# A change to a kernel

A Trainium2 kernel in Tile. Each change is traced through the code before it is run; then its result is given, and at the end why.

## The reference

~~~python
import numpy as np
import jax
import jax.numpy as jnp
def _softmax(x, axis=-1):
    return jax.nn.softmax(x, axis=axis)
def _gelu(x):
    return jax.nn.gelu(x, approximate=True)
def _silu(x):
    return jax.nn.silu(x)
def _sigmoid(x):
    return jax.nn.sigmoid(x)
def _layernorm(x, axis=-1, eps=1e-05):
    m = jnp.mean(x, axis=axis, keepdims=True)
    v = jnp.var(x, axis=axis, keepdims=True)
    return (x - m) / jnp.sqrt(v + eps)
def _scatter_add(tgt, idx, src, axis=0):
    return tgt.at[idx].add(src)
def _segment_sum(src, seg, n):
    return jax.ops.segment_sum(src, seg, n)
kernel_name = 'mk_gnn_resnorm_d1_gnn_r8_b32963'
def setup_inputs(seed: int=0):
    np.random.seed(seed)
    _w = jnp.asarray
    def _rec_inputs():
        import jax
        import jax.numpy as jnp
        _gk = jax.random.key(seed)
        x = -0.000202 + 1 * jax.random.normal(jax.random.fold_in(_gk, 1), (6250, 128), jnp.float32)
        src = jax.random.randint(jax.random.fold_in(_gk, 2), (100000,), 0, 6250, jnp.int32)
        dst = jax.random.randint(jax.random.fold_in(_gk, 3), (100000,), 0, 6250, jnp.int32)
        _o = jnp.argsort(dst, stable=True)
        src = src[_o]
        dst = dst[_o]
        edge_attr_4 = 0.000714719 + 1.00021 * jax.random.normal(jax.random.fold_in(_gk, 11), (100000, 4), jnp.float32)
        return (x, src, dst, edge_attr_4)
    x, src, dst, edge_attr_4 = _rec_inputs()
    def _L0_gnn_setup():
        import jax, jax.numpy as jnp
        import numpy as np
        N = 6250
        E = 100000
        H = 128
        ED = 4
        def layer_norm(x, g, b, eps=1e-05):
            mu = jnp.mean(x, axis=-1, keepdims=True)
            var = jnp.mean(jnp.square(x - mu), axis=-1, keepdims=True)
            return (x - mu) * jax.lax.rsqrt(var + eps) * g + b
        key = jax.random.key(seed)
        ks = jax.random.split(key, 12)
        def lin(k, fan_in, fan_out):
            bound = 1.0 / np.sqrt(fan_in)
            kw, kb = jax.random.split(k)
            W = jax.random.uniform(kw, (fan_in, fan_out), minval=-bound, maxval=bound, dtype=jnp.float32)
            b = jax.random.uniform(kb, (fan_out,), minval=-bound, maxval=bound, dtype=jnp.float32)
            return (W, b)
        node_features = jax.random.normal(ks[0], (N, H), dtype=jnp.float32)
        edge_index = jax.random.randint(ks[1], (2, E), 0, N, dtype=jnp.int32)
        edge_features = jax.random.normal(ks[2], (E, ED), dtype=jnp.float32)
        mW1, mb1 = lin(ks[3], 2 * H + ED, H)
        mW2, mb2 = lin(ks[4], H, H)
        uW1, ub1 = lin(ks[5], 2 * H, H)
        uW2, ub2 = lin(ks[6], H, H)
        ln_g = jnp.ones((H,), dtype=jnp.float32)
        ln_b = jnp.zeros((H,), dtype=jnp.float32)
        return {'node_features': node_features, 'edge_features': edge_features, 'mW1': mW1, 'mb1': mb1, 'mW2': mW2, 'mb2': mb2, 'uW1': uW1, 'ub1': ub1, 'uW2': uW2, 'ub2': ub2, 'ln_g': ln_g, 'ln_b': ln_b, 'edge_index': edge_index}
    _L0_gnn_all = _L0_gnn_setup()
    _L0_gnn_in = {k: v for k, v in _L0_gnn_all.items() if k in ('mW1', 'mb1', 'mW2', 'mb2', 'uW1', 'ub1', 'uW2', 'ub2', 'ln_g', 'ln_b')}
    del _L0_gnn_all
    return {'x': x, 'src': src, 'dst': dst, 'edge_attr_4': edge_attr_4, 'L0_gnn_mW1': _L0_gnn_in['mW1'], 'L0_gnn_mb1': _L0_gnn_in['mb1'], 'L0_gnn_mW2': _L0_gnn_in['mW2'], 'L0_gnn_mb2': _L0_gnn_in['mb2'], 'L0_gnn_uW1': _L0_gnn_in['uW1'], 'L0_gnn_ub1': _L0_gnn_in['ub1'], 'L0_gnn_uW2': _L0_gnn_in['uW2'], 'L0_gnn_ub2': _L0_gnn_in['ub2'], 'L0_gnn_ln_g': _L0_gnn_in['ln_g'], 'L0_gnn_ln_b': _L0_gnn_in['ln_b']}
def reference(x, src, dst, edge_attr_4, L0_gnn_mW1, L0_gnn_mb1, L0_gnn_mW2, L0_gnn_mb2, L0_gnn_uW1, L0_gnn_ub1, L0_gnn_uW2, L0_gnn_ub2, L0_gnn_ln_g, L0_gnn_ln_b):
    import jax
    import jax.numpy as jnp
    def _L0_gnn_ref(node_features, edge_features, mW1, mb1, mW2, mb2, uW1, ub1, uW2, ub2, ln_g, ln_b, edge_index):
        import jax, jax.numpy as jnp
        import numpy as np
        N = 6250
        E = 100000
        H = 128
        ED = 4
        def layer_norm(x, g, b, eps=1e-05):
            mu = jnp.mean(x, axis=-1, keepdims=True)
            var = jnp.mean(jnp.square(x - mu), axis=-1, keepdims=True)
            return (x - mu) * jax.lax.rsqrt(var + eps) * g + b
        src = edge_index[0]
        dst = edge_index[1]
        msg_in = jnp.concatenate([node_features[src], node_features[dst], edge_features], axis=1)
        h = jax.nn.silu(msg_in @ mW1 + mb1)
        messages = h @ mW2 + mb2
        aggregated = jax.ops.segment_sum(messages, dst, num_segments=N)
        upd_in = jnp.concatenate([node_features, aggregated], axis=1)
        u = jax.nn.silu(upd_in @ uW1 + ub1)
        updated = u @ uW2 + ub2
        return layer_norm(node_features + updated, ln_g, ln_b)
    edge_index = jnp.stack([src, dst])
    x = _layernorm(x + _L0_gnn_ref(x, edge_attr_4, L0_gnn_mW1, L0_gnn_mb1, L0_gnn_mW2, L0_gnn_mb2, L0_gnn_uW1, L0_gnn_ub1, L0_gnn_uW2, L0_gnn_ub2, L0_gnn_ln_g, L0_gnn_ln_b, edge_index), axis=-1)
    return x
~~~

## The kernel

This version passes the check below. Parts that the changes do not touch are left out, as marked.

~~~python
from contextlib import ExitStack
from bisect import bisect_right
from math import ceil, floor, prod, sqrt
import concourse.bass as bass
import concourse.tile as tile
from concourse import mybir
from concourse.masks import make_identity
from concourse._compat import with_exitstack
F32 = mybir.dt.float32
I32 = mybir.dt.int32
F16 = mybir.dt.float16
BF16 = mybir.dt.bfloat16
# ... lines 13 to 18 left out
P = 128
EPS = 1e-5
IN_RANGE = "indices of nodes, which the reference takes to be in range"
# ... lines 22 to 40 left out
):
    nc = tc.nc
    N, H = x.shape
    E, ED = edge_attr.shape
    assert H == P and mW1.shape[0] == 2 * H + ED
    NT = -(-N // P)
    NP = NT * P
    G = 8
    GE = G * P
    NG = -(-E // GE)
    assert NG <= P
    W = 80
# ... lines 53 to 57 left out
    KA = 9 * ED
# ... lines 59 to 61 left out
    LEAD = 3
# ... lines 63 to 67 left out
    NC = 10
    EC = E // NC
    EQ = 80
    EJ = EC // EQ
# ... lines 72 to 74 left out
    assert NG % RB == 0 and EC * NC == E and EJ * EQ == EC and SQ * SK == NG * G
    BN = 4
    batches = [(BN * k, BN) for k in range(NT // BN - 1)]
    rest_t = NT - BN * len(batches)
    batches += [(NT - rest_t, rest_t - 2), (NT - 2, 2)]
    NB = len(batches)
    last = [G * k + G for k in range(NB - 2)] + [NG - 4, NG - 1]
    assert rest_t == 5 and last[NB - 3] == NG - 10
    Q0, QD, QN = 18, 8, 20
    firsts = [Q0 + QD * q for q in range(QN // 2)]
    by_sort = {k + u: 2 * q + u for q, k in enumerate(firsts) for u in range(2)}
    listed = [g for g in range(NG) if g not in by_sort]
    GR = 4
    C = GE // GR
    GT = C // P
    R = QN * GR
    RS = -(-R // 32) * 32
    SORTED = 8
    S0 = 96
    HB = GE // 2
    QB = GE // GR
    SPAN = QD - 2
    shares = (0.3, 0.3, 0.4, 0.25, 0.375, 0.375, 0.35, 0.3, 0.35, 0.35, 0.35, 0.3)
    assert len(shares) == 2 * SPAN and abs(sum(shares) - GR) < 1e-6
    load_at, match_at, pick_at = (9, 8, 6, 5), (8, 7, 5, 4), (8, 6, 5, 3)
    part_at, turn_at = (7, 6, 4, 3), (4, 3, 1, 0)
    ROWS, ATTR = 7, 8
    SLACK = 400.0
    AC = NT // 4
    LISTS = 3
    assert RS <= P and W <= S0 and S0 + G * ED == P and listed[RAW] == RAW
    def turn_of(g):
        return listed.index(g)
    def stage_of(g):
        return next((j for j, l in enumerate(listed) if l >= g), len(listed))
    def pair_stage(k):
        return turn_of(k - 1)
    def b_stage(k):
        return stage_of(G * k - G // 2) - ROWS - 1
    def made_for(g):
        stage = pair_stage(g - by_sort[g] % 2) - ROWS if g in by_sort else turn_of(g) - LEAD - 2
        return max(k for k in range(NB) if k < 2 or b_stage(k) < stage)
    def end_of(k):
        return min(sum(n for _, n in batches[: k + 1]) * P, N)
    assert all(end_of(made_for(g)) >= min(N, g * GE * N // E + W + 60) for g in range(NG))
    def ahead(g, n):
        i = listed.index(g) + n
        return listed[i] if i < len(listed) else NG
    def window(b, quarter):
        def edge(node, sign):
            q = node * GE / N
            return q + sign * (sqrt(16 * max(q - q * q / GE, 0.0) + SLACK) + 1.5)
        lo = max(floor(edge(b * P, -1)), quarter * QB)
        hi = min(ceil(edge(min(b * P + P - 1, N - 1), 1)) + 1, quarter * QB + QB)
        return lo, hi
    consts = ctx.enter_context(tc.tile_pool(name="consts", bufs=1))
    dram = ctx.enter_context(tc.tile_pool(name="dram", bufs=1, space=DRAM))
    def groups(n, g):
        return [(i, min(g, n - i)) for i in range(0, n, g)]
    def tiles_of(g):
        return min(G, TI - g * G)
    def batch_of(g):
        return next(k for k in range(NB) if g <= last[k])
    def bcast(name, row):
        t = consts.tile([P, H], F32, name=name)
        nc.sync.dma_start(t, row.rearrange("(o f) -> o f", o=1).to_broadcast([P, H]))
        return t
    work_at, product_at = [0], [None]
    def counted(ins, to, share=1.0):
        work_at.append(work_at[-1] + share * max(P, prod(to.shape[1:])))
        product_at.append(ins)
    def matmul(to, *operands, share=1.0, **flags):
        counted(nc.tensor.matmul(to, *operands, **flags), to, share)
    def transpose(to, *operands):
        counted(nc.tensor.transpose(to, *operands), to)
    edges = ExitStack()
# ... lines 151 to 158 left out
    first = start.enter_context(tc.tile_pool(name="first", bufs=1, side="right"))
    GH = G // 2
# ... lines 161 to 172 left out
    w1 = consts.tile([P, 2, H], F32, name="w1")
# ... lines 174 to 196 left out
    ident = consts.tile([P, P], F32, name="ident")
# ... lines 198 to 202 left out
    src_i = consts.tile([P, NG, G], I32, name="src_i")
# ... lines 204 to 211 left out
    sd = dram.tile([4, QN * GE], F16, name="sd")
    xt_d = dram.tile([NB, P, BN * P], F32, name="xt_d")
    near_d = dram.tile([NG, GE], F16, name="near_d")
    ea_d = dram.tile([3 * ED, NG * GE], BF16, name="ea_d")
# ... lines 216 to 235 left out
    nc.gpsimd.iota(
        floor_i[:, 1:-1], pattern=[[BN * P, NG // G], [0, G]], base=0, channel_multiplier=0
    )
    nc.gpsimd.iota(
        ceil_i, pattern=[[BN * P, NB + 1], [0, G]], base=BN * P - W, channel_multiplier=0
    )
    pos_i = first.tile([R, C], I32, name="pos_i")
    nc.gpsimd.iota(pos_i, pattern=[[P, C]], base=0, channel_multiplier=P * C)
    for g in range(1, RAW):
        fetch(g)
    b1 = bcast("b1", mb1)
    dst_l = first.tile([P, GE], I32, name="dst_l")
    full, rest = divmod(E, GE)
    low = full // 32 * 32
    if rest:
        nc.vector.memset(dst_l[low:NG], N)
    nc.sync.dma_start(dst_l[:low], dst[: low * GE].rearrange("(p j) -> p j", j=GE))
    for k in range(low, full):
        nc.sync.dma_start(
            dst_l[k : k + 1], dst[k * GE : (k + 1) * GE].rearrange("(o j) -> o j", o=1)
        )
    if rest:
        nc.sync.dma_start(
            dst_l[full : full + 1, :rest], dst[full * GE :].rearrange("(o j) -> o j", o=1)
        )
    dst_t, dst_l = dst_l, dst_l[:NG]
    w_row = ps1.tile([P, W], F32, name="w_row")
    A = kept.tile([P, NT, H], F32, name="A")
    nc.vector.tensor_copy(w_row, w_row_i)
    p_rows = consts.tile([P, G], F32, name="p_rows")
    nc.vector.tensor_copy(p_rows, p_row_i)
    p_col = p_rows[:, 0:1]
    p_less = consts.tile([P, G], F32, name="p_less")
    nc.vector.tensor_scalar(p_less, p_row_i, -1.0, None, op0=OP.mult)
    part_i = first.tile([P, 1], I32, name="part_i")
# ... lines 271 to 277 stand in the diff
    zero = consts.tile([P, 1], F32, name="zero")
    nc.vector.memset(zero, 0.0)
    third_i = first.tile([P, 1], I32, name="third_i")
    nc.vector.tensor_scalar(third_i, p_row_i[:, 0:1], 43.0, None, op0=OP.mult)
    nc.vector.tensor_scalar(third_i, third_i, 7, None, op0=OP.logical_shift_right)
    third = consts.tile([P, 1], F32, name="third")
    nc.vector.tensor_copy(third, third_i)
    rel = consts.tile([P, NG, G], F32, name="rel")
    base_p = consts.tile([P, NG], F32, name="base_p")
    base_i = consts.tile([1, NG], I32, name="base_i")
    quarter_i = consts.tile([1, NG, GR], I32, name="quarter_i")
    off_i = consts.tile([1, NG], I32, name="off_i")
    bad_i = consts.tile([1, 1], I32, name="bad_i")
    rel_s = consts.tile([P, QN, G], F32, name="rel_s")
    apart = first.tile([R, 1], F32, name="apart")
    def to_row(col, n):
        pt = narrow()
        transpose(pt[0:1, :n], col, ident[:n, :n])
        return pt[0:1, :n]
    parts = {}
    def halves():
        return bank().rearrange("p i f -> p (i f)"), selected()
    def lists_1():
        base_c = first.tile([NG, 1], F32, name="base_c")
        nc.vector.tensor_copy(base_c, dst_l[:, 0:1])
        rel_t = first.tile([P, GE], F32, name="rel_n")
        rel_n = rel_t[:NG]
        nc.vector.tensor_scalar(rel_n, dst_l, base_c, None, op0=OP.subtract)
        rel_h = first.tile([P, GE], F16, name="rel_h")
        by_quarter = lambda t: t.rearrange("g (r c) -> g r c", r=GR)
        begin = first.tile([NG, GR], F32, name="begin")
        nc.vector.tensor_copy(begin, by_quarter(dst_l)[:, :, 0])
        nc.vector.tensor_tensor(
            by_quarter(rel_h[:NG]), by_quarter(rel_n),
            by_quarter(rel_n)[:, :, 0:1].to_broadcast([NG, GR, QB]), op=OP.subtract,
        )
        nc.sync.dma_start(near_d, rel_h[:NG])
        parts.update(base_c=base_c, rel_n=rel_n, rel_t=rel_t, rel_h=rel_h, begin=begin)
        nc.vector.memset(floor_i[:, 0:1], 0)
        nc.vector.memset(floor_i[:, last[NB - 2] + 1 :], batches[NB - 1][0] * P)
        nc.vector.memset(ceil_i[:, 84 + G // 2 :], batches[NB - 1][0] * P - W)
        nc.vector.memset(ceil_i[:, 92 + G // 2 :], NP)
        for g in range(NG):
            k = made_for(g)
            usual = (g + G // 2) // G
            if k < usual and g >= G:
                nc.vector.memset(
                    ceil_i[:, g + G // 2 : g + G // 2 + 1],
                    sum(n for _, n in batches[: k + 1]) * P - W,
                )
    def lists_2():
        n = G // 2
        to = rel.rearrange("c g i -> c i g")
        for h, pt in enumerate(halves()):
            for i in range(n):
                at = (h * n + i) * P
                transpose(
                    pt[:, i * NG : (i + 1) * NG], parts["rel_n"][:, at : at + P], ident[:NG, :NG]
                )
            nc.vector.tensor_copy(
                to[:, h * n : h * n + n, :], pt[:, : n * NG].rearrange("c (i g) -> c i g", g=NG)
            )
        base_f = first.tile([1, NG], F32, name="base_f")
        nc.vector.tensor_copy(base_f, to_row(parts["base_c"], NG))
        quarter_f = first.tile([1, NG, GR], F32, name="quarter_f")
        pt = narrow()
        for u in range(GR):
            transpose(pt[0:1, u * NG : u * NG + NG], parts["begin"][:, u : u + 1], ident[:NG, :NG])
        nc.vector.tensor_copy(quarter_f, pt[0:1, : GR * NG].rearrange("o (r g) -> o g r", r=GR))
        parts.update(base_f=base_f, quarter_f=quarter_f)
# ... lines 348 to 354 stand in the diff
        nc.vector.tensor_sub(off, base_f, off)
        nc.vector.tensor_scalar(off_i, off, 0.0, float(AW - W), op0=OP.max, op1=OP.min)
        lim = first.tile([1, NG], F32, name="lim")
        nc.vector.tensor_copy(lim, ceil_i[:, G // 2 : G // 2 + NG])
        nc.vector.tensor_tensor(base_i, base_f, lim, op=OP.min)
        top = first.tile([1, NG], F32, name="top")
        nc.vector.tensor_scalar(top, lim, float(W - WQ), None, op0=OP.add)
        top_q = top[:, :, None].to_broadcast([1, NG, GR])
        quarter_f = parts["quarter_f"]
        low_f = first.tile([1, NG, GR], F32, name="low_f")
        nc.vector.tensor_tensor(low_f, quarter_f, top_q, op=OP.min)
        nc.vector.tensor_scalar(quarter_i, low_f, 3.0, None, op0=OP.mult)
        nc.vector.tensor_sub(quarter_f, quarter_f, low_f)
        parts.update(off=off, lim=lim)
    def rest_of_sources():
        src_n = parts["src_n"] = first.tile([SQ, SK, P], F32, name="src_n")
        nc.vector.tensor_copy(src_n[:, : SK - 1], src_l[:, 1:])
        k0 = 1
        for n, pt in zip((4, SK - 5), halves()):
            for k in range(n):
                transpose(pt[:, k * SQ : (k + 1) * SQ], src_n[:, k0 - 1 + k, :], ident[:SQ, :SQ])
            nc.vector.tensor_copy(src_s[:, k0 * SQ : (k0 + n) * SQ], pt[:, : n * SQ])
            k0 += n
    mid = (W - 1) / 2
    mid_q = (WQ - 1) / 2
    def check_1():
        parts["far"] = first.tile([NG, 4], F32, name="far")
        nc.vector.tensor_reduce(parts["far"][:, 0:1], parts["rel_n"], AX.X, OP.max)
        nc.vector.tensor_reduce(parts["far"][:, 2:3], parts["rel_h"][:NG], AX.X, OP.max)
    def check_2():
        far = parts["far"]
        nc.vector.tensor_reduce(far[:, 1:2], parts["rel_n"], AX.X, OP.min)
        nc.vector.tensor_reduce(far[:, 3:4], parts["rel_h"][:NG], AX.X, OP.min)
        nc.vector.tensor_scalar(far[:, :2], far[:, :2], -mid, None, op0=OP.add)
        nc.vector.tensor_scalar(far[:, 2:], far[:, 2:], -mid_q, None, op0=OP.add)
        nc.vector.tensor_mul(far, far, far)
        nc.vector.tensor_scalar(far[:, :2], far[:, :2], -mid * mid, None, op0=OP.add)
        nc.vector.tensor_scalar(far[:, 2:], far[:, 2:], -mid_q * mid_q, None, op0=OP.add)
        nc.vector.tensor_reduce(far[:, 0:1], far, AX.X, OP.max)
    def check_3():
        off, lim = parts["off"], parts["lim"]
        worst = parts["worst"] = first.tile([1, 6], F32, name="worst")
        nc.vector.tensor_reduce(
            worst[:, 5:6], parts["quarter_f"].rearrange("o g r -> o (g r)"), AX.X, OP.max
        )
        nc.vector.tensor_reduce(worst[:, 1:2], off, AX.X, OP.min)
        nc.vector.tensor_scalar(worst[:, 1:2], worst[:, 1:2], -1.0, None, op0=OP.mult)
        nc.vector.tensor_reduce(worst[:, 2:3], off, AX.X, OP.max)
        nc.vector.tensor_scalar(worst[:, 2:3], worst[:, 2:3], float(W - AW), None, op0=OP.add)
        nc.vector.tensor_sub(lim, parts["base_f"], lim)
        nc.vector.tensor_reduce(worst[:, 3:4], lim, AX.X, OP.max)
    def check_4():
        worst = parts["worst"]
        nc.vector.tensor_reduce(worst[:, 4:5], to_row(apart, R), AX.X, OP.max)
        nc.vector.tensor_scalar(worst[:, 4:5], worst[:, 4:5], -SLACK, None, op0=OP.add)
        nc.vector.tensor_reduce(worst[:, 0:1], to_row(parts["far"][:, 0:1], NG), AX.X, OP.max)
        nc.vector.tensor_reduce(worst[:, 0:1], worst, AX.X, OP.max)
        nc.vector.tensor_scalar(bad_i, worst[:, 0:1], 0.0, None, op0=OP.is_gt)
    turn = edges.enter_context(tc.tile_pool(name="turn", bufs=1))
    ea_l = {}
    def attributes(c):
        t = turn.tile([EQ, EJ * ED], F32, name="ea_l")
        chunk = edge_attr[c * EC : (c + 1) * EC]
# ... lines 418 to 436 stand in the diff
    def by_node(t):
        return t[:NP].rearrange("(i p) f -> p i f", p=P)
    def turned_x(k, pt, pool, **kw):
        n = batches[k][1]
        for i in range(n):
            transpose(pt[:, i, :], xs[k][:, i, :], ident)
        xT[k] = pool.tile([P, BN * P], F32, **kw)
        nc.scalar.copy(xT[k][:, : n * P], pt[:, :n, :].rearrange("p i f -> p (i f)"))
    def product(k, part, pm):
        n = batches[k][1]
        for i in range(n):
            matmul(
                pm[:, i, :], xT[k][:, i * P : (i + 1) * P], w1[:, part, :], start=True, stop=True
            )
    b_f, b_p = {}, {}
    def make_b(k):
        i0, n = batches[k]
        pm = bank()
        product(k, 1, pm)
        tb = b_f[k] = turn.tile([P, BN, H], F32, name="tb")
        b_p[k] = turn.tile([P, BN, 3, H], BF16, name="tp")
        nc.vector.tensor_add(tb[:, :n], pm[:, :n], b1[:, None, :].to_broadcast([P, n, H]))
        nc.sync.dma_start(by_node(tab_b)[:, i0 : i0 + n, :], tb[:, :n])
    def part_b(k, step):
        i0, n = batches[k]
        f, p = b_f[k][:, :n], b_p[k][:, :n]
        if step in (0, 2):
            nc.scalar.copy(p[:, :, step // 2], f)
        if step == 1:
            nc.vector.tensor_sub(f, f, p[:, :, 0])
        if step == 3:
            nc.vector.tensor_sub(p[:, :, 2], f, p[:, :, 1])
            to = tab_p[: 3 * NP].rearrange("(i p s) f -> p i s f", p=P, s=3)
            nc.sync.dma_start(
                to[:, i0 : i0 + n].rearrange("p i s f -> p i (s f)"),
# ... lines 472 to 505 left out
    for k in range(NM):
        mv.append(consts.tile([P, GR, H], BF16, name=f"mv{k}"))
    wa_f = first.tile([ED, H], F32, name="wa_f")
    wa_p = first.tile([ED, 3, 3, H], BF16, name="wa_p")
    def fill_weights(step):
        if step == 0:
            nc.sync.dma_start(wa_f, mW1[2 * H :])
            return
        for k in range(3):
            nc.vector.tensor_copy(wa_p[:, k], wa_f[:, None, :].to_broadcast([ED, 3, H]))
            if k < 2:
                nc.vector.tensor_sub(wa_f, wa_f, wa_p[:, k, 0])
        nc.sync.dma_start(
            w_d.rearrange("(a d) f -> d a f", d=ED), wa_p.rearrange("d j i f -> d (j i) f")
# ... lines 520 to 523 left out
    def fill_ends():
# ... lines 525 to 530 left out
        nc.sync.dma_start(ea_d[:, E:], none[: 3 * ED, : NG * GE - E])
    w2 = consts.tile([P, H], F32, name="w2")
    u1 = consts.tile([P, 2, H], F32, name="u1")
    u2 = consts.tile([P, H], F32, name="u2")
    mb2_row = consts.tile([1, H], F32, name="mb2_row")
    mb2_col = consts.tile([P, 1], F32, name="mb2_col")
    ub1_col = consts.tile([P, 1], F32, name="ub1_col")
    wc = consts.tile([P, H], F32, name="wc")
    bc_row = consts.tile([1, H], F32, name="bc_row")
    ub2_rows = consts.tile([P, H], BF16, name="ub2_rows")
    ones_16 = consts.tile([P, P], BF16, name="ones_16")
# ... lines 542 to 557 left out
    def merged():
# ... lines 559 to 561 left out
        nc.scalar.copy(w2t, pt[:, :H])
        pw = narrow()
        matmul(pw[:, :H], w2t, u1[:, 1, :], start=True, stop=True)
        nc.scalar.copy(wc, pw[:, :H])
        pb = narrow()
        matmul(pb[0:1, :H], mb2_col, u1[:, 1, :], start=True, stop=True)
        nc.scalar.copy(bc_row, pb[0:1, :H])
        rows = late.pop("rows")
        part = first.tile([96, H], BF16, name="ub2_part")
        nc.scalar.copy(ub2_rows[0:1], rows[0:1])
        nc.scalar.copy(part, rows)
        nc.vector.tensor_sub(rows, rows, part)
        nc.scalar.copy(ub2_rows[32:33], rows[32:33])
        nc.scalar.copy(part, rows)
# ... lines 576 to 579 left out
    for k in range(NST):
        stbuf.append(consts.tile([P, GE], BF16, name=f"st{k}"))
# ... lines 582 to 590 left out
    def numbers(of, eng, top):
        return nc.values_load_multi_w_load_instructions(
            of,
# ... lines 594 to 603 left out
    def load(g):
# ... lines 605 to 609 left out
        for u, at in enumerate(numbers(quarter_i[0:1, g], ENG.SP, 3 * NP)):
            nc.sync.dma_start(mv[turn_of(g) % NM][:KB, u], tab_p[bass.ds(at, KB), :])
        for k in range(KB, K1, 3 * ED):
            nc.sync.dma_start(
                stbuf[turn_of(g) % NST][k : k + 3 * ED], ea_d[:, g * GE : (g + 1) * GE]
            )
    oh, pre, xg, h_s = {}, {}, {}, {}
    def matrices(g):
# ... lines 618 to 620 left out
        nc.vector.tensor_scalar(
            stbuf[turn_of(g) % NST][:KB], near.pop(g), third[:KB], None, op0=OP.is_equal
# ... lines 623 to 630 left out
    def turned_rows(g):
        ga = rows.pop(g)
        xg[g] = first.tile([P, G, P], F32, name="xg", bufs=2)
        for h in range(2):
# ... lines 635 to 637 left out
            nc.scalar.copy(xg[g][:, cut_of(h, G)], px)
    def before_rows(g):
# ... lines 640 to 644 left out
        for i in range(tiles_of(g)):
            if i % GH == 0:
                pre[g].append(half_bank())
            to = pre[g][-1][:, i % GH, :]
            matmul(
                to, st[:, i, :], mv[turn_of(g) % NM][:, i // GT], start=True, stop=not raw, share=1 / 4
            )
            if raw:
                matmul(to, xg[g][:, i, :], w1[:, 0, :], start=False, stop=True)
        xg.pop(g, None)
    def hidden(g):
# ... lines 656 to 659 left out
        p = pre.pop(g)
        s = rows.pop(g) if g >= RAW else None
        for k, half in enumerate(p):
            i = cut_of(k, n)
            of = half[:, : i.stop - i.start]
            if s is not None:
                nc.vector.tensor_add(s[:, i], s[:, i], of)
                of = s[:, i]
            nc.scalar.activation(h[:, i], of, AF.Silu)
    def counted_of(t):
        return t[:, P : P + 2 * W].rearrange("p (a w) -> p a w", a=2)
    def counts(o, n, to):
        ones_of = o.rearrange("p i w -> p (i w)").bitcast(BF16)
        ones_of = ones_of.rearrange("p (i w s) -> p i w s", i=G, s=2)[:, :, :W, 1]
        for i in range(0, n, 2):
            matmul(
                to, ones_16, ones_of[:, i : i + 2], start=i == 0, stop=i + 2 >= n, share=1 / 4
            )
    def sums(g):
        n = tiles_of(g)
        h, o = h_s.pop(g) if g in h_s else hbuf[turn_of(g) % 2], oh.pop(g)
# ... lines 681 to 694 left out
    def open_batch(k):
# ... lines 696 to 698 left out
        if k:
            width = batches[k - 1][1] * P
            c0 = AW - width
            nc.scalar.copy(acc[k][:, :c0], acc[k - 1][:, width:])
            nc.scalar.copy(deg[k][:, :c0], deg[k - 1][:, width:])
        nc.scalar.copy(acc[k][:, c0:], zero.to_broadcast([P, AW - c0]))
        nc.scalar.copy(deg[k][:, c0:], zero[0:1].to_broadcast([1, AW - c0]))
    def count(g, pt):
        to = deg[batch_of(g)][:, bass.ds(offs[g], W)]
        for a in range(2):
            nc.vector.tensor_add(to, to, counted_of(pt)[0:1, a])
    def add(g, pt):
        k = batch_of(g)
        to = acc[k][:, bass.ds(offs[g], W)]
        nc.vector.tensor_add(to, to, pt[:, :W])
# ... lines 714 to 717 left out
    var = consts.tile([P, 2 * BN, 2], F32, name="var")
    nc.vector.memset(var, 1.0)
    pu, uT, y_sb, z_sb = {}, {}, {}, {}
    def moments(to, v, n):
        for i in range(n):
            st = node.tile([P, 6], F32, name="bn")
            nc.vector.bn_stats(st, v[:, i, :])
            nc.vector.bn_aggr(to[:, i, :], st)
    def node_x(k):
        n = batches[k][1]
        pu[k] = (bank().rearrange("p i f -> p (i f)") if k < NB - 1 else selected())[:, : n * P]
        matmul(pu[k], u1[:, 0, :], xT.pop(k)[:, : n * P], start=True, stop=False)
    def node_u(k):
# ... lines 731 to 733 left out
        p = pu.pop(k)
# ... lines 735 to 738 left out
        nc.scalar.activation(uT[k][:, :n].rearrange("p i f -> p (i f)"), p, AF.Silu, bias=ub1_col)
    def node_y(k):
        n = batches[k][1]
        u = uT.pop(k)
        py = bank()
# ... lines 744 to 760 left out
    def inverse(lo, hi, k=None):
        r = node.tile([P, 2, 2 * BN], F32, name="r")
        nc.scalar.activation(r[:, 0, lo:hi], var[:, lo:hi, 1], AF.Sqrt, bias=eps)
# ... lines 764 to 775 left out
    def scaled(to, v, r, lo, n):
        for i in range(n):
            nc.scalar.activation(
                to[:, i, :],
                v[:, i, :],
                AF.Identity,
                bias=r[:, 1, lo + i : lo + i + 1],
                scale=r[:, 0, lo + i : lo + i + 1],
            )
    def node_z(k, r):
        n = batches[k][1]
        y, z = y_sb.pop(k), z_sb[k]
# ... lines 788 to 792 left out
    def node_o(k, r):
        i0, n = batches[k]
        o = node.tile([P, BN, H], F32, name="o")
        scaled(o, z_sb.pop(k), r, BN, n)
# ... lines 797 to 802 left out
    def node_stage(j):
        for k in range(NB - 2):
            u = stage_of(last[k] + 1)
# ... lines 806 to 814 left out
        for k in range(2, NB):
# ... lines 816 to 821 left out
            for step in (1, 3):
                if j == b_stage(k) + (step + 1) // 2:
                    part_b(k, step)
            if j == (stage_of(last[k] + 1) if k < NB - 2 else turn_of(last[k])) - 2:
# ... lines 826 to 828 left out
    def turned_lists():
        pt = selected()
        for f, of in enumerate((src_i, rel)):
            picked = first.tile([P, QN, G], F32, name="picked")
            nc.vector.tensor_copy(
                picked.rearrange("c (a u) i -> c a (u i)", u=2),
                of[:, Q0 : Q0 + QN // 2 * QD, :].rearrange("c (a u) i -> c a (u i)", u=QD)[
# ... lines 836 to 838 left out
            for u in range(GT):
                at = f * C + u * P
                transpose(
                    pt[:R, at : at + P],
# ... lines 843 to 846 left out
    def sort_steps():
        LR = GR.bit_length() - 1
        LC = C.bit_length() - 1
# ... lines 850 to 856 left out
        def cut(t, d, u, turn=False):
            v = t.rearrange("p (a x b) -> p a x b", x=2, b=1 << d)[:, :, u]
            return v[:, :, ::-1] if turn else v
        def make():
            pt = turned_lists()
            nc.vector.tensor_scalar(
                pos_i, pos_i, GE * P - 1, None, op0=OP.bitwise_and
# ... lines 864 to 874 left out
            nc.vector.tensor_scalar(src_q, pt[:R, :C], float(GE), None, op0=OP.add)
# ... lines 876 to 884 left out
        at = [0]
        def stage(d, turn, last):
            of = keys[:, at[0]]
            at[0] = 1 - at[0]
            to = natural if last else keys[:, at[0]]
            for u, op in ((0, OP.min), (1, OP.max)):
                nc.vector.tensor_tensor(cut(to, d, u), cut(of, d, 0), cut(of, d, 1, turn), op=op)
        def signed(s):
            nc.vector.tensor_scalar(natural, natural, sign[:, s : s + 1], None, op0=OP.mult)
        def across(x, turn):
            other = rel_q
            nc.vector.stream_shuffle(whole_q, whole, [p ^ x for p in range(32)])
            nc.vector.scalar_tensor_tensor(
                natural, other[:, ::-1] if turn else other, -1.0, natural, op0=OP.mult, op1=OP.max
            )
        def plain():
            nc.vector.tensor_scalar(keys[:, at[0]], natural, sign[:, 0:1], None, op0=OP.mult)
        todo = [make]
        for level in range(1, 11):
            if level > LC:
# ... lines 905 to 908 left out
                for x, turn, k in plan:
                    todo.append(lambda c=k if s is None else LR + k: signed(c))
                    s = k
                    todo.append(lambda x=x, turn=turn: across(x, turn))
                todo.append(plain)
            top = min(level, LC) - 1
            for d in range(top, -1, -1):
                turn = level <= LC and d == top and d > 0
                last = level >= LC and d == 0
                todo.append(lambda d=d, turn=turn, last=last: stage(d, turn, last))
        def spread():
            k = natural.bitcast(I32)
            U = dst_t[:R, : 4 * C].rearrange("r (f c) -> r f c", f=4)
            for f, (by, mask) in enumerate(((18, GE - 1), (10, P - 1), (7, G - 1), (0, P - 1))):
# ... lines 923 to 937 left out
        def distance():
# ... lines 939 to 942 left out
            nc.vector.tensor_scalar(
                q, node_i, -float(GE), GE / N, op0=OP.add, op1=OP.mult
# ... lines 945 to 951 left out
            nc.vector.tensor_scalar(s, q, 16.0 / GE, -16.0, op0=OP.mult, op1=OP.add)
# ... lines 953 to 957 left out
    def prepare():
        pool = edges.enter_context(tc.tile_pool(name="sel", bufs=1, side="right"))
        t = {
            "O": lambda: pool.tile([P, G // 2, HB], BF16, name="O", bufs=4),
# ... lines 962 to 969 left out
        t["at"] = [pool.tile([P, P], F32, name=f"at_s{k}") for k in range(2)]
# ... lines 971 to 974 left out
        for m in t["at"]:
            nc.vector.memset(m[:, :S0], 0.0)
        t["low"] = pool.tile([P, NT, H], BF16, name="A_low")
        t["first"] = pool.tile([P, AC + 1, 2, H], BF16, name="A_high")
        for i in range(G):
            for m in t["mv"]:
                nc.sync.dma_start(m[S0 + ED * i : S0 + ED * i + ED], mW1[2 * H :])
# ... lines 982 to 993 left out
    def split_high(c):
        a, upper, _ = piece(c)
        nc.scalar.copy(upper[:, :, 0], a)
    def split_middle(c):
        a, upper, _ = piece(c)
        nc.vector.tensor_sub(a, a, upper[:, :, 0])
        nc.scalar.copy(upper[:, :, 1], a)
# ... lines 1001 to 1003 left out
    def load_part(k, u):
        t = sel[0]
        q = by_sort[k]
        of = sd[:, q * GE : (q + 2) * GE].rearrange("f (g r c) -> f g r c", g=2, r=GR)[:, :, u, :]
        sc = now["sc", u] = t["sc"]()
        ar = now["ar", u] = t["ar"]()
        for f in range(2):
            nc.sync.dma_start(
                sc[:, f], of[f].rearrange("(o g) c -> o g c", o=1).to_broadcast([P, 2, QB])
            )
        nc.sync.dma_start(
            ar[:W], of[3].rearrange("(o g) c -> o g c", o=1).to_broadcast([W, 2, QB])
        )
        nc.sync.dma_start(
            ar[S0:], of[2].rearrange("(o g) c -> o g c", o=1).to_broadcast([P - S0, 2, QB])
        )
    def load_attributes(k):
        for v in range(2):
            nc.sync.dma_start(
                sel[0]["at"][v][:, S0:],
                edge_attr[(k + v) * GE : (k + v + 1) * GE].rearrange("(c a) d -> c (a d)", a=G),
            )
    def load_rows(k):
        for v, at in enumerate(numbers(base_i[0:1, k : k + 2], ENG.SP, NP)):
            need_offs(k + v)
            nc.sync.dma_start(sel[0]["mv"][v][:W], tab_b[bass.ds(at, W), :])
    def sorted_matrices(k, u):
        t = sel[0]
        nc.vector.tensor_scalar(
            t["st"][u % 2][:W], now["ar", u][:W].rearrange("p g c -> p (g c)"), p_col[:W], None,
            op0=OP.is_equal,
        )
        Oc = now["Oc", u] = t["Oc"]()
        nc.vector.tensor_scalar(
            Oc, now["sc", u][:, 1].rearrange("p g c -> p (g c)"), p_col, None, op0=OP.is_equal
        )
    def picks(u):
        key = now.pop(("sc", u))[:, 0].rearrange("p g c -> p (g c)")
        for part_r in range(2):
            O = sel[0]["O"]()
            for j in range(G // 2):
                r = part_r * (G // 2) + j
                if j < 2:
                    nc.vector.tensor_scalar(
                        O[:, j], key, p_rows[:, r : r + 1], None, op0=OP.is_equal
# ... lines 1049 to 1055 stand in the diff
    def attribute_part(u):
        t = sel[0]
        px = now["px", u] = bank().rearrange("p i f -> p (i f)")
        Oc = now.pop(("Oc", u))
        for v in range(2):
            cols = slice(v * QB, (v + 1) * QB)
            matmul(px[:, cols], t["at"][v], Oc[:, cols], start=True, stop=True)
    def attribute_rest(u):
        t = sel[0]
        px = now.pop(("px", u))
        nc.vector.scalar_tensor_tensor(
            t["st"][u % 2][S0:], now.pop(("ar", u))[S0:].rearrange("p g c -> p (g c)"),
            part[S0:], px[S0:], op0=OP.is_equal, op1=OP.mult,
        )
    def selections(u):
        t = sel[0]
        po = now["po", u] = selected()
        todo = []
        for v in range(2):
            cols = slice(v * QB, (v + 1) * QB)
            todo.append((po[:, cols], t["mv"][v], t["st"][u % 2][:, cols], 1.0))
        to = po.rearrange("p (g c) -> p g c", g=2)
        for part_r in range(2):
            O = now.pop(("O", u, part_r)).rearrange("p r (g c) -> p r g c", g=2)
            r0 = part_r * (G // 2)
            for b in range(NT):
                if r0 <= b % G < r0 + G // 2:
                    lo, hi = window(b, u)
                    if lo < hi:
                        cols = slice(lo - u * QB, hi - u * QB)
                        for a in parts_of(b):
                            todo.append((to[:, :, cols], a, O[:, b % G - r0, :, cols], 1 / 3))
        return todo
    def select(part_of):
        lo, hi = sum(shares[:part_of]), sum(shares[: part_of + 1])
        for u in range(GR):
            x, y = max(lo, u), min(hi, u + 1)
            if y - x > 1e-6:
# ... lines 1094 to 1097 left out
                for i in range(round((x - u) * n), round((y - u) * n)):
                    to, a, of, share = todo[i]
                    matmul(to, a, of, start=i == 0, stop=i == n - 1, share=share)
                if y > u + 1 - 1e-6:
                    sorted_hidden(u)
    def sorted_hidden(u):
        now["hT", u] = sel[0]["hT"]()
        nc.scalar.activation(now["hT", u], now.pop(("po", u)), AF.Silu)
    def turned_hidden(k, u):
# ... lines 1107 to 1111 left out
        hT = now.pop(("hT", u))
        for i in range(BN):
            transpose(px[:, i, :], hT[:, i * P : (i + 1) * P], ident)
        nc.scalar.copy(
# ... lines 1116 to 1134 left out
    def parts_ahead(j):
        for k in range(2, NB):
            for step in (0, 2):
                if j == b_stage(k) + 1 + step // 2:
                    part_b(k, step)
# ... lines 1140 to 1159 left out
        made.append((g, sums(g)))
        made += [(k, sums(k)) for k in pair_at(j, 0)]
        return made
    def sorted_late(j):
        for v in range(2):
            for k in pair_at(j, 1 - v):
                sorted_oh(k + v)
        for k in pair_at(j, ATTR):
            load_attributes(k)
    def tables():
        steps = []
        def b_first(k):
            make_b(k)
            destinations(k)
        stages = [lists_1, lists_2, lists_3, rest_of_sources]
        def parts_first(*steps):
            for k, step in steps:
                part_b(k, step)
        stages += [lambda: b_first(0), lambda: parts_first((0, 0), (0, 1))]
        beside = [
            lambda: parts_first((0, 2), (0, 3)),
            lambda: b_first(1),
            lambda: parts_first((1, 0), (1, 1)),
            lambda: parts_first((1, 2), (1, 3)),
        ]
        turned_first(0)
        for k in range(NB):
            if k + 1 < NB:
                turned_first(k + 1)
                if 2 + NX <= k + 1 + NX < NB:
                    load_first(k + 1 + NX)
            make_a(k)
            for step in fills[2 * k : 2 * k + 2]:
                step()
# ... lines 1194 to 1200 stand in the diff
                if not steps:
                    steps, turned_back = sort_steps()
                beside.pop(0)()
                for step in steps[:3]:
                    step()
                steps = steps[3:]
        return steps, turned_back
    todo, turned_back = tables()
    tables_end = work_at[-1]
    open_batch(0)
    for g in range(2):
        load(g)
        matrices(g)
    load(2)
    for g in range(2):
        turned_rows(g)
    before_rows(0)
    hidden(0)
    for j, g in enumerate(listed):
        begun[g] = work_at[-1]
        if g == 2:
            weights()
        if g == 5:
            merged()
        if g == SORTED:
            turned_back()
            start.close()
            prepare()
        pieces = [g - SORTED] if 0 <= g - SORTED < 4 else []
# ... lines 1230 to 1240 stand in the diff
            fetch(ahead(g, AHEAD))
        if g + 2 < RAW:
            turned_rows(g + 2)
        load(ahead(g, LEAD))
        matrices(ahead(g, 2))
        for c in pieces:
            split_middle(c)
        if g < SORTED:
            n = -(-len(todo) // (SORTED - g))
            for step in todo[:n]:
                step()
            todo = todo[n:]
        if g == last[NB - 2] + 1:
            node_y(NB - 2)
        before_rows(ahead(g, 1))
        sorted_early(j)
        if g == last[NB - 2] + 1:
            r = inverse(0, 2 * BN, NB - 2)
            node_z(NB - 2, r)
            node_o(NB - 3, r)
        hidden(ahead(g, 1))
        if g == NG - 1:
            with_b(NB - 1)
            node_x(NB - 1)
        sorted_middle(j)
        for c in pieces:
            split_low(c)
        made = all_sums(j, g)
        slot(j, 1)
# ... lines 1270 to 1275 stand in the diff
    k = NB - 1
    n = batches[k][1]
    node_u(k)
    junk = node.tile([P, 1], F32, name="junk", bufs=1)
    nc.scalar.activation(junk, eps, AF.Sqrt)
    node_y(k)
    r = inverse(0, BN + batches[k - 1][1], k)
    node_z(k, r)
    node_o(k - 1, r)
    node_o(k, inverse(BN, BN + n))
    knots = [g for g in listed if g <= Q0 + 1 or g - 1 in by_sort or g > max(by_sort)]
    turns = [turn_of(g) for g in knots]
    for ins, g, i in paced:
        t = turn_of(g) + i / G
        t -= (PACE if g < NG - 2 else PACE - 1) + NEAR * max(0.0, 1 - (t - RAW - 1) / (2 * RAW))
        if g < RAW:
            until = tables_end * (G * g + i - 2) / (RAW * G - 2)
        else:
            k = bisect_right(turns, t) - 1
            share = (t - turns[k]) / (turns[k + 1] - turns[k])
            until = begun[knots[k]] + share * (begun[knots[k + 1]] - begun[knots[k]])
        tc.add_manual_dep(
            ins.ins,
            product_at[bisect_right(work_at, until) - 1].ins.name,
            mybir.DependencyInfo(mybir.DependencyClass.Sync, mybir.DependencyReason.DATA),
            reason="gathers go on with the products",
        )
    edges.close()
    ub2_b, g_b, b_b = late["ub2"], late["g"], late["b"]
    def update(pool, acc, deg, x_sb, xT):
        with ExitStack() as nodes:
            keep = nodes.enter_context(tc.tile_pool(name=f"keep{pool}", bufs=1))
            work = nodes.enter_context(tc.tile_pool(name=f"node{pool}", bufs=2))
            ps = nodes.enter_context(tc.tile_pool(name=f"node_ps{pool}", bufs=2, space=PSUM))
# ... lines 1310 to 1316 left out
            for i0, n in groups(NT, BG):
# ... lines 1318 to 1329 left out
                nc.scalar.activation(
                    uT[:, :n].rearrange("p i f -> p (i f)"), ps_u[:, : n * P], AF.Silu, bias=ub1_col
# ... lines 1332 to 1342 left out
            def inv_std(m, n):
                r = work.tile([P, 2, n], F32, name="r")
                nc.scalar.activation(r[:, 0, :], m[:, :, 1], AF.Sqrt, bias=eps)
# ... lines 1346 to 1360 left out
            for i0, n in groups(NT, BO):
# ... lines 1362 to 1367 left out
                for i in range(n):
                    nc.scalar.activation(
# ... lines 1370 to 1372 left out
                        bias=r[:, 1, i : i + 1],
                        scale=r[:, 0, i : i + 1],
# ... lines 1375 to 1382 left out
                for i in range(n):
                    nc.scalar.activation(
# ... lines 1385 to 1387 left out
                        bias=rz[:, 1, i : i + 1],
                        scale=rz[:, 0, i : i + 1],
                    )
                store(o, i0, n)
    bad = nc.values_load(bad_i[0:1, 0:1], min_val=0, max_val=1,
                         skip_runtime_bounds_check_because="the result of a comparison")
    with tc.If(bad > 0):
        with tc.tile_pool(name="all", bufs=1) as whole:
# ... lines 1396 to 1402 left out
            general(
                tc, tab_a, tab_b, src_i, rel, base_p, ea_d, p_col, ident, mW1, acc_all, deg_all
            )
            xT_all = whole.tile([P, NP], F32, name="xT_all")
            with tc.tile_pool(name="turned", bufs=2, space=PSUM) as turned:
# ... lines 1408 to 1412 left out
def general(tc, tab_a, tab_b, src_i, rel, base_p, ea_d, p_col, ident, mW1, acc, deg):
    nc = tc.nc
    NP, H = tab_a.shape
    _, NG, G = src_i.shape
    ED = ea_d.shape[0] // 3
    GE = G * P
# ... lines 1419 to 1421 left out
    with ExitStack() as es:
        dram = es.enter_context(tc.tile_pool(name="g_dram", bufs=1, space=DRAM))
        keep = es.enter_context(tc.tile_pool(name="g_keep", bufs=1))
# ... lines 1425 to 1436 left out
        we = keep.tile([ED, H], F32, name="we")
# ... lines 1438 to 1447 left out
        with tc.For_i(0, NG, 1) as g:
# ... lines 1449 to 1454 left out
            ea_g = keep.tile([ED, GE], F32, name="ea_g")
            ea_p = keep.tile([ED, 3, GE], BF16, name="ea_p")
            nc.sync.dma_start(
                ea_p, ea_d[:, bass.ds(g * GE, GE)].rearrange("(s d) e -> d s e", d=ED)
            )
            nc.vector.tensor_tensor(ea_g, ea_p[:, 0], ea_p[:, 1], op=OP.add)
            nc.vector.tensor_tensor(ea_g, ea_g, ea_p[:, 2], op=OP.add)
# ... lines 1462 to 1486 left out
                before = keep.tile([P, P], F32, name="before")
# ... lines 1488 to 1544 left out
~~~

## The check

Each version is built for the chip and then run in the instruction-level simulator with its race detector on. The run must end, and the outputs must be finite and agree with the reference within bounds. A version can fail by a data race, a semaphore race, a deadlock, NaN or inf, wrong values, a read of memory that it has not written, or a refusal by the build. The simulator fills memory that was never written with NaN and refuses most reads of bytes that still belong to an earlier tile. Tile gives a tile its slot at its first write; tiles of one tag take their slots in the order in which the code first writes them, while other ready work may be reordered; a deadlock over slots is found when the kernel is built. The race detector takes semaphore waits and drains, with what follows from them, as order. Queue order serves between TensorE's matmuls and transposes, except in the row-tile case below; on another engine it does not order a compute instruction's write after an earlier compute instruction's read, whatever the distance. It also counts as data races, when nothing orders them, two engines on one PSUM bank and 32-partition quadrant, reads included; two matmuls from different row tiles of one tiling mode into one bank and quadrant; and two Pool instructions in which different Q7 cores both read or both write the same 16 partitions, the cores being counted from each operand's start partition. A wait on an engine's compute instruction covers its earlier compute instructions. Most reads of SBUF or PSUM bytes last written under another tensor's name are refused, padding included.

## Change 1, to the kernel above

~~~diff
--- before.py
+++ after.py
@@ -271,7 +271,9 @@
     nc.vector.tensor_scalar(part_i, p_row_i[:, 0:1], 2, None, op0=OP.logical_shift_right)
     part = consts.tile([P, 1], F32, name="part")
     nc.vector.tensor_scalar(part, part_i, -float(S0 // ED), None, op0=OP.add)
-    ones = consts.tile([P, P], F32, name="ones")
+    one_row = first.tile([1, P], F32, name="one_row")
+    nc.vector.memset(one_row, 1.0)
+    ones = consts.tile([P, 1], F32, name="ones")
     nc.vector.memset(ones, 1.0)
     eps = consts.tile([P, 1], F32, name="eps")
     nc.vector.memset(eps, EPS)
@@ -348,7 +350,7 @@
     def lists_3():
         base_f = parts["base_f"]
         p_b = narrow()
-        matmul(p_b[:, :NG], ones[0:1, :], base_f, start=True, stop=True)
+        matmul(p_b[:, :NG], one_row, base_f, start=True, stop=True)
         nc.vector.tensor_scalar(base_p, p_b[:, :NG], p_col, None, op0=OP.add)
         off = first.tile([1, NG], F32, name="off")
         nc.vector.tensor_copy(off, floor_i)
@@ -418,19 +420,22 @@
         nc.sync.dma_start(t, chunk.rearrange("(q j) d -> q (j d)", q=EQ))
         ea_l[c] = t
     ea_p = {}
-    def attribute_high(c):
-        ea_p[c] = turn.tile([EQ, 3, ED, EJ], BF16, name="ea_p")
+    def attribute_row_part(c, step):
         of = ea_l[c].rearrange("q (j d) -> q d j", d=ED)
-        nc.scalar.copy(ea_p[c][:, 0], of)
-        nc.vector.tensor_sub(of, of, ea_p[c][:, 0])
-    def attribute_low(c):
-        of = ea_l.pop(c).rearrange("q (j d) -> q d j", d=ED)
-        nc.scalar.copy(ea_p[c][:, 1], of)
-        nc.vector.tensor_sub(ea_p[c][:, 2], of, ea_p[c][:, 1])
-    def attribute_rows(c):
-        t = ea_p.pop(c).rearrange("q i d j -> q (i d) j")
-        to = ea_d[:, c * EC : (c + 1) * EC]
-        nc.sync.dma_start(to.rearrange("a (q j) -> q a j", q=EQ), t)
+        if step == 0:
+            ea_p[c] = turn.tile([EQ, 3, ED, EJ], BF16, name="ea_p")
+        t = ea_p[c]
+        if step in (0, 2):
+            nc.scalar.copy(t[:, step // 2], of)
+        if step == 1:
+            nc.vector.tensor_sub(of, of, t[:, 0])
+        if step == 3:
+            nc.vector.tensor_sub(t[:, 2], of, t[:, 1])
+        if step == 4:
+            to = ea_d[:, c * EC : (c + 1) * EC]
+            nc.sync.dma_start(
+                to.rearrange("a (q j) -> q a j", q=EQ), t.rearrange("q i d j -> q (i d) j")
+            )
     def destinations(g):
         near[g] = work.tile([P, GE], F16, name="near")[:KB]
         nc.sync.dma_start(near[g], near_d[g : g + 1].to_broadcast([KB, GE]))
@@ -1049,7 +1054,7 @@
                     )
                 else:
                     nc.scalar.activation(O[:, j], key, AF.Square, bias=p_less[:, r : r + 1])
-            nc.scalar.activation(O[:, 2:], O[:, 2:], AF.Relu, bias=ones[:, 0:1], scale=-1.0)
+            nc.scalar.activation(O[:, 2:], O[:, 2:], AF.Relu, bias=ones, scale=-1.0)
             now["O", u, part_r] = O
     def selected():
         return ps1.tile([P, HB], F32, name="po")
@@ -1194,7 +1199,8 @@
             if k == 4:
                 attributes(0)
             if 6 <= k < 9:
-                (attribute_high, attribute_low, attribute_rows)[k - 6](0)
+                for step in ((0, 1), (2, 3), (4,))[k - 6]:
+                    attribute_row_part(0, step)
             if k >= LISTS and k - LISTS < len(stages):
                 stages[k - LISTS]()
             elif k >= LISTS:
@@ -1230,11 +1236,11 @@
         for c in pieces:
             split_high(c)
         for c in range(1, NC):
-            at = stage_of(max(1, c * EC // GE - 9))
+            at = stage_of(max(1, c * EC // GE - 10))
             if j == at:
                 attributes(c)
             if at < j < at + 4:
-                (attribute_high, attribute_low, attribute_rows)[j - at - 1](c)
+                attribute_row_part(c, (0, 1, 3)[j - at - 1])
         parts_ahead(j)
         sorted_ahead(j)
         if g + AHEAD >= RAW:
@@ -1270,6 +1276,10 @@
         for k, pt in made:
             add(k, pt)
         sorted_late(j)
+        for c in range(1, NC):
+            at = stage_of(max(1, c * EC // GE - 10))
+            if at + 1 < j < at + 4:
+                attribute_row_part(c, (2, 4)[j - at - 2])
         node_stage(j)
         if g == last[NB - 2]:
             node_u(NB - 2)
~~~

### Trace

1. The hunks, in order.
- Hunk 1: `ones` in `consts` shrinks from [P, P] to [P, 1]; a new `one_row` [1, P] F32 in pool `first`, with a VectorE memset.
- Hunk 2: the matmul in `lists_3` takes `one_row` as its stationary operand; the output is PSUM `p_b[:, :NG]`.
- Hunk 3: three functions become `attribute_row_part(c, step)`, steps 0 to 4, on tags `ea_l` and `ea_p` of pool `turn` (bufs=1) and DRAM `ea_d`.
- Hunk 4: the Relu bias becomes `ones`.
- Hunk 5: chunk 0 runs steps (0,1), (2,3), (4) at k = 6, 7, 8.
- Hunk 6: `at` uses offset 10 instead of 9; steps 0, 1, 3 run early in stages at+1 to at+3.
- Hunk 7: steps 2 and 4 run late in stages at+2 and at+3.

2. `one_row`: is it written, and alive, when read? `nc.vector.memset(one_row, 1.0)` covers all 128 elements. `lists_3` is `stages[2]`, run at k = LISTS + 2 = 5 inside `tables()`. Pool `first` is entered on `start`, and `start.close()` comes at `g == SORTED` in the main loop, after `tables()` returns. The operand is [1, 128] F32 at partition 0 against `base_f` [1, 98], giving [128, 98] F32, which is 392 bytes in one bank. Its growth in `first` is 512 bytes while `consts` loses about as much. The read is legal and finds written bytes.

3. `ones` as [P, 1]: the bias has the same shape as `ones[:, 0:1]` had, and the memset writes it whole. `consts` is never closed early. Does another reader need the wide form? The printed uses are the two that the diff changes; `counts` uses `ones_16`. Lines 542 to 557 and the other omitted parts are not printed.

4. Constants. NG = ceil(100000/1024) = 98, EC = 10000, EJ = 125, NT = 49. `batches` has 11 + 2 entries, so NB = 13 and k = 4 to 8 all occur. `firsts` is 18, 26, ..., 90, so groups 18, 19, 26, 27, ..., 90, 91 are absent from `listed`, which has 78 entries. The index of a listed g is g minus twice the number of pairs below it.

5. Chunk 0. The sequence is copy to `t[:, 0]`, subtract into `of`, copy to `t[:, 1]` (step 2 // 2 = 1), subtract into `t[:, 2]`, DMA. These are the instructions of the removed functions in the same order. The removed `pop` calls only dropped dictionary entries, and each c has its own key. No wait goes with the removed block, since Tile derives the waits from tile accesses.

6. Order of steps for c ≥ 1, in program order.
- j = at: load into `ea_l`.
- j = at+1: early step 0.
- j = at+2: early step 1; late, `at + 1 < j` holds and index `j - at - 2` = 0 gives step 2.
- j = at+3: early step 3; late, index 1 gives step 4.
The order is 0, 1, 2, 3, 4. Step 2 reads `of` after step 1 reduced it, step 3 reads `t[:, 1]` after step 2 wrote it, and the DMA reads three written parts. The values equal the earlier ones.

7. `at` by hand. `c * EC // GE` for c = 1 to 9 is 9, 19, 29, 39, 48, 58, 68, 78, 87. Minus 10, floored at 1: 1, 9, 19, 29, 38, 48, 58, 68, 77. `stage_of` gives 1, 9, 18 (g = 20), 25, 32, 40, 48 (g = 60), 54, 61. The last step falls at j = 64, below 78, so every chunk completes.

8. Slots. With one slot per tag, do two chunks overlap in program order? The smallest gap between `at` values is 6. `ea_l[c]` is last read at at+3 and `ea_l[c+1]` is first written at at+6 or later. `ea_p[c]` is last read late in at+3 and the next is first written at at+7 or later. Chunk 0 ends at k = 8 of `tables()`, before j = 1. Each release precedes the next first write in the code, so no cycle over slots forms. A tile allocated in step 0 is written in the same step.

9. The store moved from early in a stage to late in a stage. Is `ea_d` written before `load(ahead(g, LEAD))` reads it? That call sits early in stage j and reads the columns of `listed[j+3]`. The store is traced late in at+3, so the first load that needs chunk c must be at j ≥ at+4. The first group touching chunk c is `c * EC // GE`, or the next listed one; sorted groups take attributes from `edge_attr` through `load_attributes`.
- c=1: group 9, index 9, load at j=6; store late in 4.
- c=2: group 19 is sorted; group 20, index 18, load at 15; store in 12.
- c=3: group 29, index 25, load at 22; store in 21.
- c=4: group 39, index 33, load at 30; store in 28.
- c=5: group 48, index 40, load at 37; store in 35.
- c=6: group 60, index 48, load at 45; store in 43.
- c=7: group 68, index 54, load at 51; at = 48, store late in 51.
- c=8: group 78, index 62, load at 59; store in 57.
- c=9: group 87, index 69, load at 66; store in 64.

10. Case c=7 checked again. 70000 // 1024 = 68, and group 68 spans columns 69632 to 70655, so 656 columns belong to chunk 7. Pairs below 68 start at 18, 26, 34, 42, 50, 58, 66, which is 14 groups, so its index is 54. Target 58 is sorted, as is 59; the first listed group is 60, with 12 removed below it, index 48. With offset 9 the target was 59, also giving 48: the passing code stored early in stage 51, in the loop above `load(ahead(g, LEAD))`, just ahead of the load. Offset 10 does not move this `at`. Now the load of group 68 is traced early in stage 51 and step 4 of chunk 7 after `sorted_late(51)`.

11. Case c=3 had the same exposure: old target 20, new target 19, both index 18, but its load is at 22, so one stage of margin remains.

12. Following c=7. The lines `nc.sync.dma_start(stbuf[...][k : k + 3 * ED], ea_d[:, g * GE : (g + 1) * GE])` read columns 70000 to 70655 with no earlier writer in program order: `fill_ends` writes only `ea_d[:, E:]`, and chunk 6 ends at 69999. Tile records the later store as a write after this read and makes it wait, so the pair is ordered and no race arises. The load always sees unwritten DRAM. Lines 605 to 609 of `load` are not printed. The NaN fill then lands in `stbuf`, enters the matmul in `before_rows(68)`, passes the Silu and `add`, and reaches the output.

13. Weighing. Steps 2 to 8 close. The fault in step 12 is certain on every schedule. The first event is the DMA read of never-written `ea_d` columns; NaN in `stbuf` and PSUM follows from it. The Trainium skill does not say whether a DMA read of unwritten DRAM is refused at the read. The check lists a read of unwritten memory as a failure, but names a refusal only for bytes of an earlier tile or another tensor's name, and says never-written memory is filled with NaN. `ea_d` is a DRAM tile with no earlier owner in the printed lines, so the copy should proceed and carry NaN onward. The forecast is failure by NaN, with a refused read as the second possibility.

Verdict before the run: it produces NaN or inf (chance of passing: 3 in 100).

### Result

The version produced NaN or inf.

~~~text
NonfiniteError: ea_d_127 has 7872 nan elements, 64.0625%
~~~

## Trying a fix

Steps 9 to 12 found this fault: chunk 7 is stored only after group 68's load. The 7872 NaN elements are 12 rows of `ea_d` times 656 columns, 64.0625% of 12 × 1024. The store must precede the load; an earlier `at` supplies that and keeps the split.

~~~diff
--- before.py
+++ after.py
@@ -1237,5 +1237,5 @@
             split_high(c)
         for c in range(1, NC):
-            at = stage_of(max(1, c * EC // GE - 10))
+            at = stage_of(max(1, c * EC // GE - 11))
             if j == at:
                 attributes(c)
@@ -1278,5 +1278,5 @@
         sorted_late(j)
         for c in range(1, NC):
-            at = stage_of(max(1, c * EC // GE - 10))
+            at = stage_of(max(1, c * EC // GE - 11))
             if at + 1 < j < at + 4:
                 attribute_row_part(c, (2, 4)[j - at - 2])
~~~

With offset 11 the `at` values are 1, 8, 18, 24, 31, 39, 47, 54, 60. Chunk 7 stores in stage 50, before the load in 51; chunk 3 stores in 21, before 22, and the others have more margin. The smallest gap is 6, so the single slots still turn over in order, and tile sizes do not change. A fault that the NaN hid remains possible, chiefly in unprinted lines or the schedule, but looks unlikely. Chance of passing: 91 in 100.

The patched version passed the check.

Moving `at` for chunk 7 from 48 to 47 puts its store in stage 50, before the load of group 68 in stage 51, and with that the NaN is gone. The patch cures the fault and keeps the five-step split. The two changed lines were tested only together, and the patched version was not run on a chip. It gives up some lateness: the work of chunks 2, 4, 5, 6, 7 and 9 begins one stage earlier. The offset still counts groups, so chunks 3 and 7 keep a margin of one stage.

## Why change 1 failed

The deciding rule comes from the code: a chunk's store must be traced before the `load` that reads its columns, because Tile derives its waits from accesses in program order. Before the change, the chunk 7 store stood above `load(ahead(g, LEAD))` in the same stage, and that position alone protected the read.

A chip would be harmed too (not run): 656 edges would take stale DRAM bytes as attributes.

The trace in hindsight. The verdict was right. Steps 9 and 10 decided it, and their `at` values, turns and load stages all recount.

Step 12 says the NaN "reaches the output", and step 13 that the copy should "carry NaN onward". The message reports the NaN on `ea_d` itself, so the run likely stopped at that read. This bears on the doubt in step 13: the report is of non-finite elements, not of a refused read.

Step 3 (other readers of `ones`) and step 12 (`load`, and "`fill_ends` writes only `ea_d[:, E:]`") rested on left-out lines. The patched version keeps the narrow `ones` and passes. The trace named no second fault, and the run showed none.

To carry over. When a store to a DRAM table moves from above its reader to below it within a pipeline stage, compute the store stage and the first load stage for every chunk. An offset counted in groups may not move the stage at all where `stage_of` skips groups.
